# A change to a kernel

A Trainium2 kernel in Tile. Each change is traced through the code before it is run; then its result is given, and at the end why.

## The inputs

From the reference program:

~~~python
kernel_name = 'mk_gnn_resnorm_d1_gnn_r16_4ca5b6'
~~~

The reference program's inputs, by name, type and shape:

~~~text
x: float32 [3125, 768]
src: int32 [53125]
dst: int32 [53125]
edge_type_3: int32 [53125]
L0_gnn_W1: float32 [3, 768, 768]
L0_gnn_q1: float32 [768, 4]
L0_gnn_k1: float32 [768, 4]
L0_gnn_b1: float32 [768]
L0_gnn_W2: float32 [3, 768, 768]
L0_gnn_q2: float32 [768, 1]
L0_gnn_k2: float32 [768, 1]
L0_gnn_b2: float32 [768]
~~~

## The kernel

This version passes the check below. Parts that the changes do not touch are left out, as marked.

~~~python
from bisect import bisect_right
from contextlib import ExitStack
import concourse.bass as bass
import concourse.tile as tile
from concourse import mybir
from concourse._compat import with_exitstack
from concourse.masks import make_identity
F32 = mybir.dt.float32
F32R = mybir.dt.float32r
F16 = mybir.dt.float16
BF = mybir.dt.bfloat16
I32 = mybir.dt.int32
AF = mybir.ActivationFunctionType
ALU = mybir.AluOpType
AX = mybir.AxisListType
ENG = mybir.EngineType
PSUM = bass.MemoryType.PSUM
DRAM = bass.MemoryType.DRAM
P = 128
NEG_SLOPE = 0.2
EPS = 1e-16
LN_EPS = 1e-5
# ... lines 23 to 28 stand in the diff
        self.engine, self.cycles, self.done = engine, 0, []
    def add(self, i, to, moving):
        n = 1
        for k in to.shape[1:]:
            n *= k
        if moving.dtype == F32:
            n *= 4
            if to.shape[0] <= 32:
                n //= 4
        self.cycles += max(n, 64)
        self.done.append((self.cycles, i.ins.name))
        return i
    def matmul(self, to, weights, moving, **more):
        return self.add(self.engine.matmul(to, weights, moving, **more), to, moving)
    def transpose(self, to, a, unit):
        return self.add(self.engine.transpose(to, a, unit), to, a)
    def before(self, cycles):
        i = bisect_right(self.done, (cycles, "~"))
        return self.done[i - 1][1] if i else None
def _index(ap):
    return bass.IndirectOffsetOnAxis(ap=ap, axis=0)
SL = 17
CAP = SL * P
SLF = 14
FRONT = 256
BACK = CAP + P + 256
WINDOW = ((0,), (0,), (0,), (0, 1), (0, 1), (1,), (1,), (1,), (1, 2), (1, 2), (2,), (2,), (2, 3), (2, 3), (3,), (3,),
          (3,))
NARROW = ((0,), (0, 1), (0, 1), (1, 2), (1, 2), (2,), (2, 3), (3,), (3, 4), (3, 4), (4, 5), (4, 5), (5, 6), (5, 6),
          (6, 7), (6, 7), (7,))
WHOLE = 2
CUT = 8
STEPS2 = {"first": (8.4, 9, 9.05, 11.3, 11.35, 17.4),
          "second": (16.35, 17.5, 17.55, 19.8, 19.85, 25.9),
          "f": (-4, 5),
          "marks": 3,
          "h": (26.1, 26.45, 28.4, 28.5, 34.52, 34.6, 34.62),
          "d": ((37, 38.5, 16), (43.2, 45.2, 20), (45.5, 47, 16), (51.7, 53.7, 20)),
          "second0": (13.3, 13.35, 13.4, 13.5, 13.6, 13.65),
          "sums0": (13.45, 13.55),
          "busy": ((0.3, 40), (9.02, 12)),
          "copy": 0.1,
          "tail": 1,
          "move": 3.3,
          "warm": (9, 6),
          "w2": 17.05}
# ... lines 75 to 81 stand in the diff
          "d": ((19.5, 22.5, 7), (22.8, 26.2, 5)),
          "y": (26.6, 26.7, 26.8, 29.5, 29.6),
          "x": 30}
@with_exitstack
def kernel_body(
    ctx: ExitStack,
    tc: tile.TileContext,
    x: bass.AP,
    x_t: bass.AP,
    w1_t: bass.AP,
    src: bass.AP,
    dst: bass.AP,
    etype: bass.AP,
    layers,
    out: bass.AP,
):
    nc = tc.nc
    N, D = x.shape
    R = layers[0]["W"].shape[0]
    E = src.shape[0]
    NB = (N + P - 1) // P
    NP = NB * P
    DT = D // P
    HALF = D // 2
    l1, l2 = layers
    H1 = l1["H"]
    F1 = D // H1
    EP = 125
    ET = E // EP
    assert EP * ET == E and D % P == 0 and H1 == 4 and l2["H"] == 1 and R == 3
    RW = D + 4
    HW = RW // 2
    EARLY = 6
    GB = NB - 4
    NX = 14
    CW = F1 + 1
    LL = FRONT + E + BACK
    NK = (NB - 1) * SL + SLF
    V, S, G, T = nc.vector, nc.scalar, nc.gpsimd, Counted(nc.tensor)
    OOB = float(1 << 20)
    dram = ctx.enter_context(tc.tile_pool(name="fdram", bufs=1, space=DRAM))
    keep = ctx.enter_context(tc.tile_pool(name="keep", bufs=1))
    first_rows = {0: 0, 1: 1, 2: 2}
    ed_d = dram.tile([4, LL], F32, name="ed_d")
    dr_d = dram.tile([1, LL], BF, name="dr_d")
    tab1 = dram.tile([NP * R, RW], F32, name="ftab1")
    tab2 = dram.tile([NP * R, RW], F32, name="ftab2")
    xb_d = dram.tile([NP + P, D], F32, name="xb_d")
    q1_d = dram.tile([NP + P, H1 * R * 3], BF, name="q1_d")
    w2_d = dram.tile([R * DT * P, 2 * D], F32, name="w2_d")
    ident = keep.tile([P, P], F32, name="fident")
    make_identity(nc, ident)
    row = keep.tile([P, P], F32, name="frow")
    G.iota(row, pattern=[[1, P]], base=0, channel_multiplier=0, allow_small_or_imprecise_dtypes=True)
    col = keep.tile([P, 1], F32, name="fcol")
    G.iota(col, pattern=[[0, 1]], base=0, channel_multiplier=1, allow_small_or_imprecise_dtypes=True)
    rel3 = keep.tile([P, R, 3], F32, name="rel3")
    for r in range(R):
        V.memset(rel3[:, r, :], float(r))
    starts = keep.tile([1, 3, 32], I32, name="starts")
    V.memset(starts, 0)
    n_all = keep.tile([P, NB + 1], F32, name="n_all")
# ... lines 144 to 170 left out
    class Buffers:
        def __init__(self, more):
            w = [("W", i) for i in range(R * DT)]
            self.waiting = w[:DT] + [("x", b) for b in range(2)]
            for m in range(DT // 2, R * DT // 2):
                self.waiting += w[2 * m:2 * m + 2] + [("T", 2 * m), ("T", 2 * m + 1)]
# ... lines 177 to 214 left out
    def prepare(work, pools, wide, half):
# ... lines 216 to 234 left out
        V.tensor_scalar(dB, di, BIG, None, op0=ALU.mult)
# ... lines 236 to 246 left out
        V.scalar_tensor_tensor(rx, si, float(R), ti, op0=ALU.mult, op1=ALU.add)
# ... lines 248 to 270 left out
        V.tensor_tensor(junk, dB, win[:, REACH:ET + REACH], op=ALU.is_equal)
# ... lines 272 to 280 left out
        T.matmul(pc[:1, :2], ones, cnt, start=True, stop=True)
        V.tensor_copy(bad, pc[:1, :2])
        yield
    def times(to, a, parts):
        for f in range(DT // 2):
            for i, t in enumerate(parts):
                for c in range(2):
                    o = 32 * (2 * i + c)
                    T.matmul(to[o:o + 32, :P], a[:, DT // 2 * i + f, :], t[:, f, c * P:(c + 1) * P], start=(f == 0),
# ... lines 290 to 293 left out
    def weights_kq(buf, work, psum, kqr, kqs, split, piece, rows_out, more):
        V.memset(kqs, 0.0)
        V.tensor_copy(kqs[:, :, 0:8], kqr.rearrange("p t s h -> p t (s h)"))
        def warm(n):
            bank = psum.tile([P, 512], F32, name="bank", bufs=2)
            for _ in range(n):
                T.matmul(bank[:, :P], ident, ident, start=True, stop=True)
        parts = {}
        def turn(m):
            r, t = divmod(2 * m, DT)
            made = parts[m] = []
            if r == 0:
                for i in range(2):
                    pt = psum.tile([P, 2, 512], F32, name="pt", bufs=2)
                    for c in range(2):
                        for f in range(DT // 2):
                            T.transpose(pt[:, c, f * P:(f + 1) * P], buf["W", 2 * m + c][:, (3 * i + f) * P:(3 * i + f + 1) * P],
                                        ident)
                    made.append(pt)
            for i in range(2):
# ... lines 314 to 319 left out
                else:
                    made.append(buf["T", 2 * m + i].rearrange("p (f n) -> p f n", f=DT // 2))
            for c in (range(2) if m != 2 else (1, 0)):
                i = 2 * m + c
                hi, lo = (w[:, :, :F1] for w in heads(t + c, r))
                own = buf["W", i].rearrange("p (h f) -> p h f", h=H1)
                S.copy(hi, own)
                (V if i % 3 == 2 else G).tensor_sub(lo, own, hi.bitcast(F32))
                if i == 5:
                    split(0)
                buf.free("W", i)
        prod = {}
        def product(m):
            r, t = divmod(2 * m, DT)
            pk = psum.tile([P, 512], F32, name="bank", bufs=2)
            times(pk, kqs, parts.pop(m))
            if r > 0:
                for i in range(2):
                    buf.free("T", 2 * m + i)
            sm = work.tile([P, P], F32, name="sm", bufs=2)
            S.copy(sm, pk[:, :P])
            prod[m] = r, t, sm
        def place(r, t, sm):
            pb = psum.tile([P, 2, 512], F32, name="pt", bufs=2)
            T.transpose(pb[:, 0, :P], sm, ident)
            parts = pb[:, 0, :P].rearrange("p (g k) -> p g k", g=4)[:, :, :8]
            g = work.tile([P, 2, 8], F32, name="g16", bufs=2)
            V.tensor_copy(g, parts[:, 2:4])
            w = pb[:, 1, :16].rearrange("p (c k) -> p c k", c=2)
            V.tensor_add(w, g, parts[:, 0:2])
            k, o = divmod(r, WHOLE)
            for a, (hi, lo) in ((w[:, :, :H1], [m[:, t:t + 2, o * RW + F1:(o + 1) * RW:CW] for m in weights[k]]),
                                (w[:, :, H1:], [m[:, t:t + 2, RW + r:WB:R] for m in weights[1]])):
                V.tensor_copy(hi, a)
                V.tensor_sub(lo, a, hi.bitcast(F32))
        def placed(m):
            place(*prod.pop(m))
        warm(STEPS2["warm"][0])
        turn(0)
        turn(1)
        product(0)
        warm(STEPS2["warm"][1])
        turn(2)
        product(1)
        warm(STEPS2["warm"][1])
        placed(0)
        product(2)
        placed(1)
        placed(2)
        split(1)
        for r in range(1, R):
            m = 3 * r
            for j in range(4):
                piece()
                rows_out(1)
                if j < 3:
                    turn(m + j)
                    product(m + j)
                if j > 0:
                    placed(m + j - 1)
                if r == 1:
                    more(1)
    def base(b):
        return SLF + (b - 1) * SL if b else 0
    def slots(b):
        return SL if b else SLF
# ... lines 386 to 391 stand in the diff
        if b in first_rows:
            i = rfirst[:, first_rows[b]]
        return G.indirect_dma_start(out=to, out_offset=None, in_=tab, in_offset=_index(i[:, j:j + 1]),
                                    bounds_check=NP * R - 1, oob_is_err=False)
    reached = {}
    whole_dep = mybir.DependencyInfo(mybir.DependencyClass.Sync, mybir.DependencyReason.DATA)
    def paced(i, stage, b, j, ahead, waits=True):
        if j == 0:
            reached[stage, b] = T.cycles
        if waits and (stage, b - 1) in reached and b > 1:
            a, e = reached[stage, b - 1], reached[stage, b]
            name = T.before((e if ahead < 0 else a) + (j + ahead) * (e - a) / SL)
            tc.add_manual_dep(i.ins, name, whole_dep, reason="the gathers keep the pace of the products")
    def start(b, into):
        if b == 0:
            return 0
        if b not in into:
            into[b] = nc.sync.value_load(starts[0:1, 0, b:b + 1], min_val=0, max_val=E)
        return into[b]
    def nodes(b, t):
        if b == 0:
            return t[0:P]
        return t[bass.ds(nc.sync.value_load(starts[0:1, 1, b:b + 1], min_val=0, max_val=N), P)]
    def at(t, rw, off, ap, s):
        c = t[rw:rw + 1, bass.ds(s + (FRONT + off), 1)]
        return bass.AP(tensor=c.tensor, offset=c.offset, ap=ap)
    a_st = {}
    edge_rows = []
    c_st = {}
    xs = {}
    def c_load(work, b):
        r0 = start(b, regs)
        n = slots(b)
        nx = work.tile([P, 1], F32, name="nx", bufs=1)
        nc.sync.dma_start(nx, at(ed_d, 1, n * P, [[0, P], [1, 1]], r0))
        dw = work.tile([SL, P], F32, name="dw", bufs=1)
        nc.sync.dma_start(dw[:n], at(ed_d, 1, 0, [[P, n], [1, P]], r0))
        c_st[b] = nx, dw
    def a_load(pre, b):
        s = a_st[b] = {}
        r0 = start(b, regs)
        s["T"] = edge_rows[b % 2]
        nc.sync.dma_start(s["T"][:3 * SL], at(ed_d, 0, 0, [[LL, 3], [P, SL], [1, P]], r0))
    def s_load(b, parts):
        s = a_st[b]
        r0 = start(b, regs)
        s["sT"] = []
        a = 0
        for t in parts:
            n = min(t.shape[-1] // P, SL - a)
            nc.sync.dma_start(t[:, :n * P], at(dr_d, 0, a * P, [[0, P], [1, n * P]], r0))
            s["sT"] += [t[:, i * P:(i + 1) * P] for i in range(n)]
            a += n
        s["parts"] = [t[:, :t.shape[-1] // P * P] for t in parts]
    def q_at(b):
        a_st[b]["at"] = nodes(b, q1_d)
    def q_load(b, to):
        a_st[b]["q"] = to
        nc.sync.dma_start(to, a_st[b].pop("at"))
    def feature_rows(t):
        if t < H1:
            return [(0, t * F1, P)]
# ... lines 454 to 460 left out
        to, n = ((D, 4), (RW + D, 2))[c]
# ... lines 462 to 465 left out
    def d_products(groups, due):
        turns = 0
        for b, p in groups:
# ... lines 469 to 472 left out
            for t in range(DT):
                for s, w in ((0, 0), (0, 1), (1, 0)):
                    T.matmul(po[:, :n], xt[b][:, s, t, :], weights[k][w][:, t, f:f + n], start=(i == 0),
# ... lines 476 to 481 left out
        to = tab1[b * P * R:(b + 1) * P * R, :].rearrange("(p r) f -> p r f", r=R)
# ... lines 483 to 497 left out
    def phase1(pre, work, psum, left, due, more):
# ... lines 499 to 503 left out
        def a_index(b):
            s = st[b]
            t = s["pi"] = work.tile([P, 64], F32, name="pi", bufs=2)
            for i in range(2):
                for j in range(4):
                    V.transpose(t[32 * j:32 * j + 32, 32 * i:32 * i + 32],
                                s["T"][32 * i:32 * i + 32, 32 * j:32 * j + 32])
# ... lines 511 to 548 left out
            more = work.tile([1, 2], F32, name="more", bufs=1)
# ... lines 550 to 574 left out
        def a_q2(b):
# ... lines 576 to 579 left out
            for j in range(SL):
                T.matmul(pq[:, j // hs, (j % hs) * nq:(j % hs + 1) * nq], s["sT"][j],
# ... lines 582 to 642 left out
            ev.setdefault(n, []).append((f, a))
        TAIL = 6 * (GB - 1)
        S0 = 10
        when(8, pad_rows)
        for b in range(NB):
            c = S0 + 5 * b
            when(c - 3 if b else S0 - 1, c_load, work, b)
            when(c - 2 if b else S0 - 1, a_load, pre, b)
            when(c + 1, a_index, b)
            when(c + 2, a_index2, b)
            when(c + 1, c_next, b)
            q = max(c + 1, 6 * b + 2)
            if b < GB:
                k = (q, q, q, q + 3, q + 3, q + 4, q + 5)
            else:
                q = max(c + 2, 6 * GB + 4 + 2 * (b - GB))
                e = 6 * NB - 5 + b - GB
                k = (q, 6 * NB - 14 + b - GB, 6 * NB - 5, q + 5, e, e, e)
            for n, f in zip(k, (s_load1, q_at, q_load1, a_q, a_oh, a_q2, a_q3)):
                when(n, f, b)
            if b > 1:
                t, e = {2: (2, 4), 3: (3, 10), GB: (TAIL - 8, TAIL - 3), GB + 1: (TAIL - 7, TAIL), GB + 2: (TAIL - 6, TAIL - 2), GB + 3: (TAIL - 5, TAIL - 1)}.get(
                    b, (6 * b - 11, 6 * b - 8))
                if b > 2:
                    when(t, d_load, b)
                when(e, d_split, b)
            when(5 * b + 2, p_load, b)
            when(5 * b + 5, p_plus, b)
        when(S0 + 5 * NB, a_last)
        for i in range(R * DT):
            when(6 * (2 + i), w_load, i)
            when(6 * (2 + i) + 2, w_split, i)
        for p, (r, f, n) in enumerate(((0, 0, HW), (0, HW, D - HW), (1, 0, HW), (1, HW, D - HW))):
            when(TAIL + 4 * p + 5, second_weights, r, f, n)
        for c in range(2):
            when(TAIL + 10 + 8 * c, second_kq, c)
        for n in range(2, max(max(ev), 6 * NB) + 1):
            if n < 10:
                more(2)
            for f, a in ev.get(n, ()):
                f(*a)
            next(left, None)
            while len(due) > (n < 6 * NB - EARLY - 1):
                d_row(outs[len(outs_used) % len(outs)], work, *due.pop(0))
                outs_used.append(0)
    def w2_rows():
        return extra.rearrange("p n f -> p (n f)")[:, :DT * D].rearrange("p (t f) -> p t f", t=DT)
    def w2_load(i):
        t, p = divmod(64 * i, P)
        nc.sync.dma_start(w2_rows()[p:p + 64, t], l2["W"][WHOLE, 64 * i:64 * i + 64, :])
    def phase2(work, psum):
        bias1 = work.tile([P, F1], F32, name="fbias1", bufs=1)
        def bias_load():
            for h in range(H1):
                nc.sync.dma_start(bias1[32 * h:32 * h + 32],
                                  l1["b"][None, h * F1:(h + 1) * F1].to_broadcast([32, F1]))
        ring = [(shared, i) for i in range(9)] + [(extra, i) for i in range(NX)]
        banks[:] = [psum.tile([P, 512], F32, name=f"po{i}", bufs=1) for i in range(2)]
        rows = [work.tile([P, RW], F32, name=f"r2_{i}", bufs=1) for i in range(WHOLE)]
        tails = [work.tile([P, 4], F32, name=f"t2_{i}", bufs=1) for i in range(2)]
        for t in [t[:, D:] for t in rows] + tails:
# ... lines 704 to 710 stand in the diff
        landed = {}
        def row_at(k):
            t, i = ring[k % len(ring)]
            return t[:, i, :]
        def gather(k):
            b, j = slot(k)
            i = gather_rows(row_at(k), tab1, b, j)
            paced(i, 2, b, j, -5.5)
            landed[b, j] = i.ins.name
        def part(b, u):
            return (0, CUT) if u == 0 else (CUT, slots(b))
        def places(b, u):
            r = range(*part(b, u))
            return [(j, WINDOW[j][0]) for j in r] + [(j, WINDOW[j][1]) for j in r if len(WINDOW[j]) > 1]
        def f_load(b, u):
            a, e = part(b, u)
            f = st["f", b, u] = exbuf.tile([H1 * (SL - CUT), W3 + 1], F32, name="f", bufs=2)
            nc.sync.dma_start(f[:H1 * (e - a)], at(ed_d, 3, a * P - REACH - 1, [[P, e - a], [0, H1], [1, W3 + 1]],
                                                   start(b, regs)))
        def alpha(b, u):
            if u == 0:
                st["a", b] = work.tile([P, SL, H1], F32, name="a", bufs=2)
            a = st["a", b]
            i, e = (0, CUT + 1) if u == 0 else (CUT + 1, slots(b))
            for i_, e_, g in stretches(ring, lambda j: base(b) + j, i, e):
                key = g.rearrange("p n (h f) -> p n h f", h=H1)[:, :, :, F1]
# ... lines 737 to 749 stand in the diff
            pa, f = st["pa", b, u], st.pop(("f", b, u))[:n]
            F = work.tile([H1 * (SL - CUT), W3], F32, name="F", bufs=1)[:n]
            V.tensor_tensor_scan(F, f[:, 0:W3], pa[:n, P - REACH:2 * P + REACH], -3e38, op0=ALU.add, op1=ALU.max)
            B = work.tile([H1 * (SL - CUT), P + REACH], F32, name="B", bufs=1)[:n]
            V.tensor_tensor_scan(B[:, ::-1], f[:, REACH + 1:W3 + 1][:, ::-1], F[:, REACH:][:, ::-1], -3e38,
                                 op0=ALU.add, op1=ALU.max)
            e = st["e", b, u] = work.tile([H1 * (SL - CUT), P], F32, name="e", bufs=2)[:n]
            V.tensor_sub(e, pa[:n, P:2 * P], B[:, :P])
            S.activation(e, e, AF.Exp)
        def back(b, u):
            e = st.pop(("e", b, u))
            n = e.shape[0]
            T.transpose(st["pa", b, u][:, 3 * P:3 * P + n], e, ident[:n, :n])
        def marks(b):
            o = st["marks", b] = work.tile([P, 24, 32], F32, name="marks", bufs=1)
            n = 0
            for u in range(2):
                at_ = places(b, u)
                i = 0
                while i < len(at_):
                    e, (j, t) = i, at_[i]
                    while e < len(at_) and at_[e] == (j + e - i, t):
                        e += 1
                    V.tensor_tensor(o[:, n + i:n + e, :], row[:, None, 32 * t:32 * t + 32].to_broadcast([P, e - i, 32]),
                                    dl[:, b, j:j + e - i, None].to_broadcast([P, e - i, 32]), op=ALU.is_equal)
                    i = e
                n += len(at_)
        def weigh(b, u):
            a, e_ = part(b, u)
            n = H1 * (e_ - a)
            sel = st["sel", b, u] = work.tile([P, 13, H1, 32], F32, name="sel", bufs=2)
            p = st.pop(("pa", b, u))[:, 3 * P:3 * P + n].rearrange("p (j h) -> p j h", h=H1)
            at_ = places(b, u)
            off = u * len(places(b, 0))
            i = 0
            while i < len(at_):
                e, j = i, at_[i][0]
                while e < len(at_) and at_[e][0] == j + e - i:
                    e += 1
                V.tensor_tensor(sel[:, i:e], st["marks", b][:, off + i:off + e, None, :].to_broadcast([P, e - i, H1, 32]),
                                p[:, j - a:j - a + e - i, :, None].to_broadcast([P, e - i, H1, 32]), op=ALU.mult)
                i = e
        def sums(b, u, part=None):
            if u == 0 and part != 1:
                blk[b] = {"acc": [None, None]}
            acc = blk[b]["acc"]
            every = sorted(places(b, 0)) + sorted(places(b, 1))
            mine = places(b, u)
            sel = st["sel", b, u]
            n = (len(mine) + 1) // 2
            for j, t in sorted(mine)[{None: slice(None), 0: slice(n), 1: slice(n, None)}[part]]:
                c = t // 2
                own = [x for x in every if x[1] // 2 == c]
                if (j, t) == own[0]:
                    acc[c] = psum.tile([P, 512], F32, name=f"acc{c}", bufs=1)
                last = [x for x in every if x[1] == t][-1]
                for h in range(H1):
                    i_ = T.matmul(acc[c][32 * h:32 * h + 32, t % 2 * CW:(t % 2 + 1) * CW], sel[:, mine.index((j, t)), h, :],
                                  row_at(base(b) + j)[:, h * CW:(h + 1) * CW], start=((j, t) == own[0]),
                                  stop=((j, t) == last), skip_group_check=True)
                    tc.declare_no_dep(i_.ins, landed[b, j], reason="the ones of this slot wait for its rows")
# ... lines 811 to 841 left out
        def busy(n):
            po = banks[0]
            for _ in range(n):
                T.matmul(po[:, :P], ident, ident, start=True, stop=True)
        def turned(s, c):
            for t in range(4):
                T.transpose(s["pt"][:, c, t * P:(t + 1) * P], s["y"][:, t, c * P:(c + 1) * P], ident)
# ... lines 849 to 890 left out
        def d_products(b):
            s = blk[b]
            hT = s["hT"]
            for p, (f, n) in enumerate(PIECES2):
                po = s["po", p] = banks[p % 2]
                i = 0
                for t in range(DT):
                    for k, w in ((0, 0), (0, 1), (1, 0)):
                        T.matmul(po[:, :n], hT[:, k, t, :], weights[0][w][:, t, f:f + n], start=(i == 0),
# ... lines 900 to 902 left out
        def d_part(b):
# ... lines 904 to 906 left out
            next(s["parts"])
# ... lines 908 to 916 left out
            s = blk[b]
            po = s.pop(("po", p))
            n = D + 1 - HW
            if p == 1:
                t = tails[b % 2]
                V.tensor_copy(t[:, 0:1], po[:, n:n + 1])
                V.tensor_copy(q2f[:, b, 0:2], po[:, n + 1:n + 3])
                nc.sync.dma_start(s["rows"][:, WHOLE, D:], t)
            if p == 3:
                V.tensor_copy(q2f[:, b, 2:3], po[:, n:n + 1])
        ev = []
        def when(k, f, *a):
            ev.append((k, len(ev), f, a))
        when(10, bias_load)
        for k, n in STEPS2["busy"]:
            when(k, busy, n)
        late = 15
        when(base(late), moves)
        for i in range(NB - 1):
            when(base(late) + STEPS2["move"] + i * (NB - 1 - late) * SL / (NB - 2), move, i + 1)
        when(NK + 1, moved_all)
        for b in range(NB):
            at_0 = base(b + 1) - SL
            when(max(at_0 + STEPS2["marks"], 0.5), marks, b)
            for u, name in enumerate(("first", "second")):
                when(max(at_0 + STEPS2["f"][u], 0.1 + 0.1 * u), f_load, b, u)
                for d, f in zip(STEPS2[name], (alpha, turn, scan, back, weigh, sums)):
                    if b > 0:
                        when(at_0 + d, f, b, u)
                if b == 0:
                    for d, f in zip(STEPS2["second0" if u else name], (alpha, turn, scan, back, weigh, sums)):
                        if u == 1 or f is not sums:
                            when(d, f, b, u)
                    if u == 0:
                        for i, d in enumerate(STEPS2["sums0"]):
                            when(d, sums, b, u, i)
            for d, f in zip(STEPS2["h"], (e_y, e_x, e_h, h_row, e_t, e_s, e_s2)):
                when(at_0 + d, f, b)
            n = 0
            for i, (a, e, m) in enumerate(STEPS2["d"]):
                for j in range(m):
                    when(at_0 + a + (e - a) * j / m, d_part, b)
                    n += 1
                    for p in range(4):
                        if n == 18 * (p + 1):
                            when(at_0 + a + (e - a) * j / m + STEPS2["copy"], d_row, b, p)
                            when(at_0 + a + (e - a) * j / m + STEPS2["tail"], d_tail, b, p)
            assert n == 72
        ev += [(k, -1, gather, (k,)) for k in range(NK)]
        ev += [(NK + 12, len(ev) + b, x_load3, (b,)) for b in range(len(xbs))]
        for i in range(D // 64):
            when(base(NB - 1) + STEPS2["w2"] + 0.3 * i, w2_load, i)
        for k, _, f, a in sorted(ev, key=lambda e: e[:2]):
            f(*a)
    def x_load3(b):
        nc.sync.dma_start(xbs[b % len(xbs)], nodes(b, xb_d))
    def phase3(work, psum):
        w2 = w2_rows()
        rows = [w.bitcast(F32).rearrange("p t w -> p (t w)").rearrange("p (n f) -> p n f", f=RW) for w in weights[0]]
        ring = [(t, i) for t in rows for i in range(DT * WA // RW)]
        ring += [(extra, i) for i in range(-(-DT * D // RW), NX)] + [(shared, i) for i in range(len(xbs), 9)]
# ... lines 978 to 984 stand in the diff
        stored = []
        landed = {}
        one = work.tile([P, P], F32, name="one", bufs=1)
        V.memset(one, 1.0)
        def places(b):
            w = [list(x) for x in NARROW[:slots(b)]]
            w[-1] += range(w[-1][-1] + 1, 8)
            return [(j, x[0]) for j, x in enumerate(w)] + [(j, t) for j, x in enumerate(w) for t in x[1:]]
        def runs(b):
            o = places(b)
            a = 0
            while a < len(o):
                e, (j, t) = a, o[a]
                while e < len(o) and o[e] == (j + e - a, t):
                    e += 1
                yield a, e, j, t
                a = e
        def turns(b):
            o = [[x for x in sorted(places(b)) if x[1] // 2 == t] for t in range(4)]
            return [[x[i] for x in o if i < len(x)] for i in range(max(map(len, o)))]
        def row_at(k):
            t, i = ring[k % len(ring)]
            return t[:, i, :]
        near = work.tile([P, NB, SL], F32, name="near", bufs=1)
        V.tensor_single_scalar(near, dl, 255.0, op=ALU.min)
        whole = work.tile([P, 2, NB, SL], F32, name="whole", bufs=1)
        V.tensor_scalar(whole[:, 0], rel, float(WHOLE), 256.0, op0=ALU.is_equal, op1=ALU.mult)
        V.tensor_scalar(whole[:, 1], whole[:, 0], -1.0, 256.0, op0=ALU.mult, op1=ALU.add)
        for u in range(2):
            V.tensor_add(whole[:, u], whole[:, u], near)
        n_places = max(len(places(b)) for b in range(2))
        code = work.tile([P, NB, n_places], F32, name="code", bufs=1)
        for g, b in ((slice(0, 1), 0), (slice(1, NB), 1)):
            for a, e, j, t in runs(b):
                V.tensor_single_scalar(code[:, g, a:e], whole[:, t % 2, g, j:j + e - a], -16.0 * t, op=ALU.add)
        wide = [min(x[0], 6) for x in NARROW]
        asked = work.tile([P, NB, SL], F32, name="asked", bufs=1)
        V.scalar_tensor_tensor(asked, rel, 256.0, near, op0=ALU.mult, op1=ALU.add)
        for j in range(SL):
            if wide[j]:
                V.tensor_single_scalar(asked[:, :, j], asked[:, :, j], -16.0 * wide[j], op=ALU.add)
        span = 32 + 16 * (8 - wide[SLF - 1] - 2)
        node = work.tile([P, R, span], F32, name="node", bufs=1)
        for r in range(R):
            V.tensor_single_scalar(node[:, r], row[:, :span], 256.0 * r, op=ALU.add)
        bank = psum.tile([P, 512], F32, name="bc", bufs=1)
        dense = [psum.tile([P, 512], F32, name=f"D{c}", bufs=1) for c in range(2)]
        cuts = ((0, 512), (512, D - 512))
        wanted = bank[:, 448:480]
        for k in range(2):
            V.tensor_single_scalar(wanted[:, 16 * k:16 * k + 16], row[:, :16], 256.0 * k, op=ALU.add)
        half = work.tile([P, 2], F32, name="half", bufs=1)
        hi = work.tile([P, 1], I32, name="hi", bufs=1)
        V.tensor_copy(hi, col)
        V.tensor_single_scalar(hi, hi, 16, op=ALU.bitwise_and)
        V.tensor_single_scalar(half[:, 1:2], hi, 0.0, op=ALU.is_gt)
        V.tensor_single_scalar(half[:, 0:1], hi, 0.0, op=ALU.is_equal)
        both = [work.tile([P, P], F32, name=f"both{u}", bufs=1) for u in range(2)]
        id4 = ident.rearrange("p (t s i) -> p t s i", s=2, i=16)
        for u in range(2):
            V.memset(both[u], 0.0)
            V.tensor_add(both[u].rearrange("p (t s i) -> p t s i", s=2, i=16)[:, :, u, :], id4[:, :, 0, :],
                         id4[:, :, 1, :])
        def gather(k):
            b, j = slot(k)
            i = gather_rows(row_at(k), tab2, b, j)
            paced(i, 3, b, j, 4, j % 4 == 1)
            landed[b, j] = i.ins.name
        def f_load(b):
            s = blk[b]
            s["f"] = exbuf.tile([H1 * (SL - CUT), W3 + 1], F32, name="f", bufs=2)[:SL]
            nc.sync.dma_start(s["f"], at(ed_d, 3, -REACH - 1, [[P, SL], [1, W3 + 1]], start(b, regs)))
        def a_q(b):
            s = blk[b]
            s["qd"] = work.tile([P, R, P], F32, name="qd", bufs=1)
            for r in range(R):
                S.activation(s["qd"][:, r], ident, AF.Copy, scale=q2f[:, b, r:r + 1])
        def a_q2(b):
            s = blk[b]
            pq = s["pq"] = bank
            T.matmul(pq[:, :R * P], one, s["qd"].rearrange("p r n -> p (r n)"), start=True, stop=True)
        def a_q3(b, a, e):
            s = blk[b]
            if a == 0:
                s["qe"] = work.tile([P, SL], F32, name="qe", bufs=2)
            q = s["pq"][:, :R * P].rearrange("p (r n) -> p r n", r=R)
            for j in range(a, e):
                n = span if (b == 0 and j == SLF - 1) else 32
                n0 = 16 * wide[j]
                junk = work.tile([P, R, span], F32, name="junk", bufs=2)[:, :, :n]
                V.scalar_tensor_tensor(junk, node[:, :, :n], asked[:, b, j:j + 1], q[:, :, n0:n0 + n],
                                       op0=ALU.is_equal, op1=ALU.mult, accum_out=s["qe"][:, j:j + 1])
        def a_alpha(b):
            s = blk[b]
            a = work.tile([P, SL], F32, name="a", bufs=2)
            for i, e, g in stretches(ring, lambda j: base(b) + j, 0, slots(b)):
                V.tensor_add(a[:, i:e], s["qe"][:, i:e], g[:, :, D])
            if slots(b) < SL:
# ... lines 1083 to 1092 stand in the diff
            F = work.tile([SL, W3], F32, name="F", bufs=1)
            V.tensor_tensor_scan(F, f[:, 0:W3], pa[:SL, P - REACH:2 * P + REACH], -3e38, op0=ALU.add, op1=ALU.max)
            B = work.tile([SL, P + REACH], F32, name="B", bufs=1)
            V.tensor_tensor_scan(B[:, ::-1], f[:, REACH + 1:W3 + 1][:, ::-1], F[:, REACH:][:, ::-1], -3e38,
                                 op0=ALU.add, op1=ALU.max)
            s["e"] = work.tile([SL, P], F32, name="e", bufs=2)
            V.tensor_sub(s["e"], pa[:SL, P:2 * P], B[:, :P])
        def a_exp(b):
            e = blk[b]["e"]
            S.activation(e, e, AF.Exp)
        def a_back(b):
            s = blk[b]
            T.transpose(s["pa"][:, 3 * P:3 * P + SL], s["e"], ident[:SL, :SL])
        def marks(b):
            n = len(places(b))
            o = blk[b]["marks"] = work.tile([P, 32, 32], F32, name="marks", bufs=2)
            V.tensor_tensor(o[:, :n], wanted[:, None, :].to_broadcast([P, n, 32]),
                            code[:, b, :n, None].to_broadcast([P, n, 32]), op=ALU.is_equal)
        def weigh(b):
            o = blk[b]["marks"]
            p = blk[b]["pa"][:, 3 * P:3 * P + SL]
            at_ = places(b)
            a = 0
            while a < len(at_):
                e, j = a, at_[a][0]
                while e < len(at_) and at_[e][0] == j + e - a:
                    e += 1
                u = o[:, a:e]
                V.tensor_tensor(u, u, p[:, j:j + e - a, None].to_broadcast([P, e - a, 32]), op=ALU.mult)
                a = e
        def sums(b, i):
            s = blk[b]
            if i == 0:
                s["acc"] = [psum.tile([P, 2, 512], F32, name=f"acc{u}", bufs=1) for u in range(2)]
            at_ = places(b)
            for o in turns(b)[i:i + 1]:
                for c in range(2):
                    for j, w in o:
                        u = w % 2
                        t = w // 2
                        own = [x for x in sorted(at_) if x[1] == w]
                        m = T.matmul(s["acc"][u][32 * t:32 * t + 32, c, :HALF + 2 * c], s["marks"][:, at_.index((j, w)), :],
                                     row_at(base(b) + j)[:, c * HALF:][:, :HALF + 2 * c], start=((j, w) == own[0]),
                                     stop=((j, w) == own[-1]))
                        tc.declare_no_dep(m.ins, landed[b, j], reason="the scores of this slot wait for its rows")
        def r_own(b, c):
            s = blk[b]
            if c == 0:
                s["A"] = work.tile([P, 2, HALF], F32, name="A", bufs=1)
            S.activation(s["A"][:, c], s["acc"][0][:, c, :HALF], AF.Identity, scale=half[:, 1:2])
        def r_other(b, c):
            s = blk[b]
            V.scalar_tensor_tensor(s["A"][:, c], s["acc"][1][:, c, :HALF], half[:, 0:1], s["A"][:, c],
                                   op0=ALU.mult, op1=ALU.add)
        def r_zc(b):
            s = blk[b]
            s["z"] = work.tile([P, 2], F32, name="z", bufs=2)
            for u in range(2):
                V.tensor_copy(s["z"][:, u:u + 1], s["acc"][u][:, 1, HALF + 1:HALF + 2])
        def r_z(b):
            s = blk[b]
            for u in range(2):
                T.matmul(bank[:, 384:385], both[u], s["z"][:, u:u + 1], start=(u == 0), stop=(u == 1))
# ... lines 1156 to 1174 left out
        def r_turn(b, c):
            s = blk[b]
            for t in range(3):
                T.transpose(dense[c][:, t * P:(t + 1) * P], s["A"][:, c, t * P:(t + 1) * P], ident)
# ... lines 1179 to 1190 left out
        def d_part(b):
# ... lines 1192 to 1194 left out
            next(s["parts"])
        def d_products(b):
            s = blk[b]
            for to, (f, n) in zip(dense, cuts):
                if split(b):
                    for i, (a, w) in enumerate(((ATs[0], w2h), (ATs[1], w2h), (ATs[0], w2l))):
                        for t in range(DT):
                            T.matmul(to[:, :n], a[:, t * P:(t + 1) * P], w[t][:, f:f + n], start=(i + t == 0),
# ... lines 1203 to 1205 left out
                for t in range(DT):
                    T.matmul(to[:, :n], s["AT"][:, t * P:(t + 1) * P], w2[:, t, f:f + n], start=(t == 0),
                             stop=(t == DT - 1))
                    yield
        def windows():
            lim = work.tile([P, 2, SL], F32, name="lim", bufs=1)
            for j in range(SL):
                assert {w // 2 for w in NARROW[j]} <= set(WINDOW[j])
# ... lines 1214 to 1226 left out
        def windows2(out_):
            T.matmul(bank[:1, 384:385], out_, rel3[:, 1, 0:1], start=True, stop=True)
# ... lines 1229 to 1258 left out
        def e_out(b):
# ... lines 1260 to 1274 left out
            if b > 0:
                tc.add_manual_dep(i.ins, stored[-1].name, whole_dep, reason="the next group's rows go over this one's")
# ... lines 1277 to 1280 left out
        for b in range(NB):
# ... lines 1282 to 1305 left out
            assert n == 2 * DT * each
# ... lines 1307 to 1317 left out
    with tc.manual_schedule():
        with tc.tile_pool(name="share", bufs=1) as pool:
# ... lines 1320 to 1324 left out
            with tc.tile_pool(name="wbuf", bufs=1) as wbuf:
                weights[0] = [wbuf.tile([P, DT, WA], F32R, name=f"wa{s}") for s in "HL"]
                with tc.tile_pool(name="wrest", bufs=1) as wrest, tc.tile_pool(name="pre", bufs=1) as pre:
# ... lines 1328 to 1333 left out
                    for i in range(2):
                        edge_rows.append(pre.tile([64, P], F32, name=f"T{i}"))
# ... lines 1336 to 1338 left out
                    def more(n):
                        for _ in range(n):
                            next(bits, None)
                    with tc.tile_pool(name="work0", bufs=1) as work, tc.tile_pool(
                        name="psum0", bufs=1, space=PSUM
                    ) as psum:
# ... lines 1345 to 1359 left out
                        weights_kq(buf, work, psum, kqr, kqs, split, lambda: next(left), rows_out, more)
# ... lines 1361 to 1387 left out
):
# ... lines 1389 to 1398 left out
    assert EP * ET == E and D % P == 0
# ... lines 1400 to 1402 left out
    assert GG * GJ == ET
    dram = ctx.enter_context(tc.tile_pool(name="dram", bufs=1, space=DRAM))
    const = ctx.enter_context(tc.tile_pool(name="const", bufs=1))
    wpool = ctx.enter_context(tc.tile_pool(name="wpool", bufs=1))
    ident = const.tile([P, P], F32, name="ident")
    make_identity(nc, ident)
    ident16 = const.tile([P, P], BF, name="ident16")
    nc.vector.tensor_copy(ident16, ident)
    row = const.tile([P, P], F32, name="row")
    nc.gpsimd.iota(row, pattern=[[1, P]], base=0, channel_multiplier=0,
                   allow_small_or_imprecise_dtypes=True)
# ... lines 1414 to 1422 left out
    def load_weights(ly):
        H = ly["H"]
# ... lines 1425 to 1435 left out
    def attention_weights(ly, w, kq, work, psum):
        H = ly["H"]
        for r in range(R):
            for t in range(DT):
                wT = work.tile([P, DT, P], F32, name="wT")
                for g in range(2):
                    pt = psum.tile([P, 512], F32, name="pt")
                    for j in range(3):
                        nc.tensor.transpose(pt[:, j * P:(j + 1) * P], w[:, t, r, g, j * P:(j + 1) * P], ident)
# ... lines 1445 to 1450 left out
    def table_rows(ly, work):
        H = ly["H"]
# ... lines 1453 to 1457 left out
    def dense(ly, block, w, rows, tab, qtab, work, psum, before=None):
        H = ly["H"]
# ... lines 1460 to 1465 left out
        for b in range(NB):
# ... lines 1467 to 1471 left out
            for g in range(2):
                pt = psum.tile([P, 512], F32, name="pt")
                for j in range(3):
                    nc.tensor.transpose(pt[:, j * P:(j + 1) * P], xb[:, (3 * g + j) * P:(3 * g + j + 1) * P], ident)
# ... lines 1476 to 1561 left out
        to = prep.tile([EP, ET], I32, name="to")
        nc.vector.scalar_tensor_tensor(to, lo, float(NS), hi, op0=ALU.mult, op1=ALU.add)
# ... lines 1564 to 1587 left out
        nc.vector.scalar_tensor_tensor(last, sb, float(P), last, op0=ALU.mult, op1=ALU.add)
        nc.vector.tensor_scalar(dest, last, col, None, op0=ALU.add)
        return scattered
    def read_slots(prep, psum, scattered):
# ... lines 1592 to 1596 left out
        for k0 in range(0, NSP, P):
# ... lines 1598 to 1600 left out
            nc.tensor.transpose(pd[:m, :], dl[:, k0:k0 + m], ident)
# ... lines 1602 to 1606 left out
    def edges(ly, tab, qtab, agg, work, psum):
        H = ly["H"]
# ... lines 1609 to 1626 left out
        def scores(k):
            s = st[k]
            al = work.tile([P, H], F32, name="al", bufs=7)
            nc.vector.tensor_add(al, s["g"][:, RW - H:RW], s["q"][:, :H])
            nc.vector.scalar_tensor_tensor(al, al, NEG_SLOPE, al, op0=ALU.mult, op1=ALU.max)
# ... lines 1632 to 1637 left out
            s.update(al=al, sT=sT, pen=pen, sel=sel)
        def by_node(k):
            s = st[k]
            pa = psum.tile([P, H, P], F32, name="pa", bufs=2)
            for h in range(H):
                nc.tensor.matmul(pa[:, h, :], s["al"][:, h:h + 1].to_broadcast([P, P]), ident, is_transpose=True,
                                 start=(h == 0), stop=False, skip_group_check=True)
            nc.tensor.matmul(pa, ident16, s["pen"][:, None, :].to_broadcast([P, H, P]), start=False, stop=True,
                             skip_group_check=True)
            s.update(pa=pa)
        def maxima(k):
            s = st[k]
            tm = work.tile([P, H], F32, name="tm", bufs=2)
            nc.vector.tensor_reduce(tm, s["pa"], AX.X, ALU.max)
# ... lines 1652 to 1665 left out
        def weights(k):
            s = st[k]
            ex = work.tile([P, H], F32, name="ex", bufs=3)
            nc.vector.tensor_sub(ex, s["al"], s["pm"])
# ... lines 1670 to 1720 left out
    def per_node(ly, n, a, plus, work):
        H = ly["H"]
# ... lines 1723 to 1764 left out
    with tc.tile_pool(name="ework", bufs=2) as work, tc.tile_pool(name="epsum", bufs=2, space=PSUM) as psum:
        w2, kq2 = load_weights(l2)
        edges(l1, tab1, qtab1, agg1, work, psum)
    with tc.tile_pool(name="dwork2", bufs=2) as work, tc.tile_pool(name="dpsum2", bufs=2, space=PSUM) as psum:
# ... lines 1769 to 1785 left out
    with tc.tile_pool(name="ework2", bufs=2) as work, tc.tile_pool(name="epsum2", bufs=2, space=PSUM) as psum:
# ... lines 1787 to 1845 left out
~~~

## The check

Each version is built for the chip and then run in the instruction-level simulator with its race detector on. The run must end, and the outputs must be finite and agree with the reference within bounds. A version can fail by a data race, a semaphore race, a deadlock, NaN or inf, wrong values, a read of memory that it has not written, or a refusal by the build. The simulator fills memory that was never written with NaN and refuses most reads of bytes that still belong to an earlier tile. Tile gives a tile its slot at its first write; tiles of one tag take their slots in the order in which the code first writes them, while other ready work may be reordered; a deadlock over slots is found when the kernel is built. The race detector takes semaphore waits and drains, with what follows from them, as order. Queue order serves between TensorE's matmuls and transposes, except in the row-tile case below; on another engine it does not order a compute instruction's write after an earlier compute instruction's read, whatever the distance. It also counts as data races, when nothing orders them, two engines on one PSUM bank and 32-partition quadrant, reads included; two matmuls from different row tiles of one tiling mode into one bank and quadrant; and two Pool instructions in which different Q7 cores both read or both write the same 16 partitions, the cores being counted from each operand's start partition. A wait on an engine's compute instruction covers its earlier compute instructions. Most reads of SBUF or PSUM bytes last written under another tensor's name are refused, padding included.

## Change 1, to the kernel above

~~~diff
--- before.py
+++ after.py
@@ -23,6 +23,7 @@
 BIG = float(2**100)
 NOWHERE = 1 << 13
 REACH = 64
+assert 2 * REACH == P
 GRP = 8
 class Counted:
     def __init__(self, engine):
@@ -75,7 +76,7 @@
 STEPS3 = {"f": -13,
           "marks": -5,
           "q": (-19, -17.27, -3.5, -2),
-          "s": (1.9, 2.2, 2.35, 2.4, 5.6, 5.7, 9.5),
+          "s": (1.9, 3.0, 3.05, 3.1, 5.6, 5.7, 9.5),
           "round": 0.9,
           "r": (16.7, 16.7, 16.72, 16.75, 19.25, 19.3, 16.71, 16.73, 20.5, 20.6),
           "t": (16.74, 16.78),
@@ -386,6 +387,8 @@
     def slot(k):
         return divmod(k - SLF + SL, SL) if k >= SLF else (0, k)
     W3 = P + 2 * REACH
+    def sides(pa):
+        return pa[:, P - REACH:P - REACH + 2 * (P + REACH)].rearrange("n (s f) -> n s f", s=2)[:, ::-1, :REACH]
     regs = {}
     def gather_rows(to, tab, b, j):
         i = ridx[:, b]
@@ -704,7 +707,8 @@
             V.memset(t, 0.0)
             V.memset(t[:, 1:2], 1.0)
         als = [work.tile([P, SL + 2, H1], F32, name=f"al{i}", bufs=1) for i in range(2)]
-        for t in als:
+        near = [work.tile([P, SL, H1], F32, name=f"near{i}", bufs=1) for i in range(2)]
+        for t in als + near:
             V.memset(t, 0.0)
         st = {}
         blk = {}
@@ -737,13 +741,17 @@
                 V.tensor_add(a[:, i_:e_], pall[:, b, i_:e_], key)
                 V.memset(key, 1.0)
             V.scalar_tensor_tensor(als[b % 2][:, 1 + i:1 + e], a[:, i:e], NEG_SLOPE, a[:, i:e], op0=ALU.mult, op1=ALU.max)
+            al, to = als[b % 2], near[b % 2]
+            n = max(i, 1)
+            V.tensor_copy(to[:REACH, n - 1:e - 1], al[:REACH, 1 + n:1 + e])
+            n = min(e, SL - 1)
+            V.tensor_copy(to[P - REACH:, 1 + i:1 + n], al[P - REACH:, 1 + i:1 + n])
         def turn(b, u):
             a, e = part(b, u)
             n = H1 * (e - a)
             pa = st["pa", b, u] = psum.tile([P, 512], F32, name=f"pa{u}", bufs=1)
-            for c in range(3):
-                T.transpose(pa[:n, c * P:(c + 1) * P],
-                            als[b % 2][:, a + c:e + c].rearrange("p j h -> p (j h)"), ident)
+            T.transpose(pa[:n, P:2 * P], als[b % 2][:, 1 + a:1 + e].rearrange("p j h -> p (j h)"), ident)
+            T.transpose(sides(pa[:n]), near[b % 2][:, a:e].rearrange("p j h -> p (j h)"), ident)
         def scan(b, u):
             a, e_ = part(b, u)
             n = H1 * (e_ - a)
@@ -978,7 +986,8 @@
         spare_rows = work.tile([P, 4, RW], F32, name="spare_rows", bufs=1)
         ring += [(spare_rows, i) for i in range(4)]
         als = [work.tile([P, SL + 3], F32, name=f"al2_{i}", bufs=1) for i in range(2)]
-        for t in als:
+        next_to = [work.tile([P, SL], F32, name=f"next{i}", bufs=1) for i in range(2)]
+        for t in als + next_to:
             V.memset(t, 0.0)
         blk = {b: {} for b in range(NB)}
         st = {}
@@ -1083,10 +1092,12 @@
                 V.tensor_copy(a[:, slots(b):], s["qe"][:, slots(b):])
             al = als[b % 2]
             V.scalar_tensor_tensor(al[:, 1:SL + 1], a, NEG_SLOPE, a, op0=ALU.mult, op1=ALU.max)
+            V.tensor_copy(next_to[b % 2][:REACH, :SL - 1], al[:REACH, 2:SL + 1])
+            V.tensor_copy(next_to[b % 2][P - REACH:, 1:], al[P - REACH:, 1:SL])
         def a_turn(b):
             pa = blk[b]["pa"] = psum.tile([P, 512], F32, name="pa", bufs=1)
-            for c in range(3):
-                T.transpose(pa[:SL, c * P:(c + 1) * P], als[b % 2][:, c:c + SL], ident)
+            T.transpose(pa[:SL, P:2 * P], als[b % 2][:, 1:SL + 1], ident)
+            T.transpose(sides(pa[:SL]), next_to[b % 2], ident)
         def a_scan(b):
             s = blk[b]
             pa, f = s["pa"], s["f"]
~~~

### Trace

1. Hunks in order.
   - `assert 2 * REACH == P` is new.
   - `STEPS3["s"]` moves its second to fourth times from 2.2, 2.35, 2.4 to 3.0, 3.05, 3.1.
   - `sides(pa)` is a new view of a PSUM tile.
   - Phase 2 gains `near0`, `near1` of [128, 17, 4] fp32 in `work`, set to zero.
   - `alpha` gains two Vector copies.
   - `turn` goes from three transposes into bank `pa{u}` to two.
   - Phase 3 gains `next0`, `next1` of [128, 17], two copies in `a_alpha`, and two transposes in `a_turn` for three.

2. The assertion: REACH = 64 and P = 128, so 128 == 128 holds.

3. What does `sides` address? The slice is `pa[:, 64:448]`, 384 columns inside a 512-column bank. Splitting by s=2 gives f=192: s=0 starts at column 64, s=1 at 256. After `[:, ::-1, :REACH]` the order is 256..319, then 64..127. The view is [n, 2, 64], with steps -192 and 1. The output's 128 elements in order are the source's partitions 0..127. Partitions 0..63 therefore go to columns 256..319 and partitions 64..127 to 64..127.

4. Which values belong there? In the old code c=2 put `als[..., j+2]`, the next slot, in columns 256..383, of which `scan` reads up to 2P+REACH = 320: its partitions 0..63. c=0 put `als[..., j]`, the previous slot, in 0..127, read from column 64: its partitions 64..127. So `near[:64, j]` must be slot j+1 and `near[64:, j]` slot j-1. The reversal matches that assignment.

5. Phase 2 `alpha`, u=0: i=0, e=9. First n=1: `to[:64, 0:8]` takes `al[:64, 2:10]`, slots 1..8. Then n=min(9,16)=9: `to[64:, 1:10]` takes `al[64:, 1:10]`, slots 0..8. `turn(b,0)` reads `near[:, 0:8]`. Entry 7 needs slot 8 below and slot 6 above, both present; entry 0 above is the memset zero, just as `als[:, 0]` was.

6. u=1 for b>0: i=9, e=17. First n=9: `to[:64, 8:16]` takes `al[:64, 10:18]`, slots 9..16. Then n=16: `to[64:, 10:17]` takes `al[64:, 10:17]`, slots 9..15. `turn(b,1)` reads 8:17. Entry 8 is slot 9 below, slot 7 above (from u=0); entry 9 above is slot 8, also from u=0; entry 16 below is never written after the memset, so zero, as `als[:, 18]` was. Lengths agree in each copy: 8, 9, 8, 7.

7. Block 0, u=1: e=14. Lower half: `to[:64, 8:13]` takes `al[:64, 10:15]`. Upper half: `to[64:, 10:15]` takes `al[64:, 10:15]`. The turn reads 8:14; entry 13 below is still zero, matching `als` index 15, not yet written in that buffer. Could block 2, reusing near0, see leftovers of block 0? It rewrites 0:16 below and 1:17 above, everything but the two permanently zero edges. No stale entry remains.

8. Does reassigning `n` or naming `al, to` harm `alpha`? After the copies the function ends; `a` and `e` are not rebound. `near` in phase 3 is a separate local with another tag, `near`. `next_to` does not hide the builtin `next`, which `d_part` calls.

9. Orders in phase 2. The copies read `al` just written by `scalar_tensor_tensor` on Vector. The Trainium skill's VectorE page says the pipeline drain alone does not make such a read safe; these are Tile-tracked tensors outside any critical section, so the semaphore is generated. Is a later write of `als[0]` at b+2 ordered after the copy's read? The second transpose needs `near`, so it waits for the copies; `scan` on Vector reads `pa` columns written by that transpose and waits for it. Thus Vector has waited beyond its own copies before block b+2. Likewise, overwriting `near` at b+2 comes after the transpose that read it.
   Half overlap: `alpha(b,1)` writes near entries 8:16 and 10:17, while `turn(b,0)` reads 0:8; disjoint.

10. PSUM coverage. The first transpose writes 128..255, the second 64..127 and 256..319. `F` reads `pa[:n, 64:320]`, the subtraction 128:256, and `back` writes 384 upward, read by `weigh`. Columns 0..63 and 320..383 are now unwritten; no printed line reads them. All three ranges lie in one 2 KiB bank. A later transpose's flag clearing touches bits and not data, and nothing accumulates here. The PSUM page's two-slot pairing concerns 1- and 2-byte transposes, whereas this is fp32. Both turn transposes contract over all 128 rows, so they share a row tile, and queue order suffices.

11. Is the operand form legal? The output is [n, 2, 64] with a negative middle step, against a 128-column identity. The partition axis remains dim 0 with n = 32 or 36. The addresses are 4-byte multiples. Reversed access already occurs as `B[:, ::-1]`, though on Vector. PSUM output with 128 elements fits a bank. Whether the builder insists on equal ranks between output and identity is not printed; the Trainium skill does not say. This stays open as a residual risk. `Counted.add` multiplies `to.shape[1:]`: 2*64 = 128, the same count as a flat output.
    The Vector copies use partitions 0..63 and 64..127 with equal input and output starts, one SBUF tensor input each, so the two-input quadrant hang condition is not met.

12. Phase 3: `next_to[:64, 0:16]` takes `al[:64, 2:18]`, slots 1..16; `next_to[64:, 1:17]` takes `al[64:, 1:17]`, slots 0..15. Lengths are 16 and 16. Edge entries are zero from the memset, as `al[:, 18]` and `al[:, 0]` were. For block 0 the slots from 14 on hold what the `qe` copy gave before, the same data as in the old transposes. `a_scan` reads columns 64:320 for all 17 rows; all are written. The scan again ties Vector behind the second transpose.

13. The moved times: turn 3.0, scan 3.05, exp 3.1; back 5.6 and weigh 5.7 stay. Their mutual order is unchanged, and alpha at 1.9 still precedes. `pa` has one buffer; the previous block's weigh was at 5.7-17 = -11.3, and its sums read `marks`, not `pa`. The `f` tile with two buffers is loaded at -13 and again for the next block at 4, after the scan at 3.05. Moving later crosses previous-block dense work (19.5-17 = 2.5 onward), which uses `D0` and `D1`, not `pa`. The loop that emits it is left out.

14. Pacing: fewer transposes change `T.cycles`, so `T.before` names other instructions, but always already emitted ones; a gather cannot depend forward. Should the name move, row order still comes from Tile's tracking. The `declare_no_dep` calls rest on the alpha path: sums need `sel`, which needs the transposes, which need `alpha`, whose `key` read waits for the gathered rows. In phase 2 `alpha(b,0)`, and for u=1 `alpha(b,0)` together with `alpha(b,1)`, still covers each slot used in `turn(b,u)`, directly through `als[1+a:1+e]`. Phase 3 likewise keeps `g[:, :, D]` feeding `al`.

15. Space: near adds 2*272 = 544 bytes per partition in phase 2, next 2*68 = 136 in phase 3, before padding. Totals cannot be formed from the printed lines.

16. Weighing: values, edge zeros, coverage and orders all close. The riskiest access is the reversed split output of `T.transpose(sides(pa[:n]), ...)`; `F`'s read of `pa[:n, P - REACH:2 * P + REACH]` finds every column written, in the right order. What remains is an unseen shape rule or a tight pool. A pass is forecast.

Verdict before the run: it passes the check (chance of passing: 80 in 100).

### Result

The version passed the check. It also gave the right result on a Trainium2 chip.

## Why change 1 passed

A near version failed with a data race:

~~~text
PsumBankConflict: PSUM bank conflict (core 0): PE WRITE(pa0_6314) and the earlier PE WRITE(pa0_6314) both use PSUM bank 2, partitions 0-31, and nothing orders them: the earlier instruction is PE instruction #3766 and engine PE is only synchronized with PE instructions through #3725. PSUM collision: two Tensor Engine matmuls from different row tiles (stationary operands at SBUF partitions 64 and 0, tiling mode 64x128) write the same PSUM bank quadrant (partitions 0-31 and 0-31) without ordering. The PE array runs different row tiles of one tiling mode concurrently; on trn2 this is NRT error 1004 (PSUM_COLLISION) at 4 or more fp32 columns per matmul and silently wrong sums at 1-2 columns.
[cut]
~~~

From that version to this one (the hunks that bear on the fault; 3 others are left out):

~~~diff
--- before.py
+++ after.py
@@ -387,6 +388,6 @@
         return divmod(k - SLF + SL, SL) if k >= SLF else (0, k)
     W3 = P + 2 * REACH
-    def reached_cols():
-        return (P - REACH, range(P - REACH, P)), (P, range(P)), (2 * P, range(REACH))
+    def sides(pa):
+        return pa[:, P - REACH:P - REACH + 2 * (P + REACH)].rearrange("n (s f) -> n s f", s=2)[:, ::-1, :REACH]
     regs = {}
     def gather_rows(to, tab, b, j):
@@ -740,12 +742,15 @@
                 V.memset(key, 1.0)
             V.scalar_tensor_tensor(als[b % 2][:, 1 + i:1 + e], a[:, i:e], NEG_SLOPE, a[:, i:e], op0=ALU.mult, op1=ALU.max)
+            al, to = als[b % 2], near[b % 2]
+            n = max(i, 1)
+            V.tensor_copy(to[:REACH, n - 1:e - 1], al[:REACH, 1 + n:1 + e])
+            n = min(e, SL - 1)
+            V.tensor_copy(to[P - REACH:, 1 + i:1 + n], al[P - REACH:, 1 + i:1 + n])
         def turn(b, u):
             a, e = part(b, u)
             n = H1 * (e - a)
             pa = st["pa", b, u] = psum.tile([P, 512], F32, name=f"pa{u}", bufs=1)
-            for f, p in reached_cols():
-                c = f // P
-                T.transpose(pa[:n, f:f + len(p)], als[b % 2][p.start:p.stop, a + c:e + c].rearrange("p j h -> p (j h)"),
-                            ident[p.start:p.stop, p.start:p.stop])
+            T.transpose(pa[:n, P:2 * P], als[b % 2][:, 1 + a:1 + e].rearrange("p j h -> p (j h)"), ident)
+            T.transpose(sides(pa[:n]), near[b % 2][:, a:e].rearrange("p j h -> p (j h)"), ident)
         def scan(b, u):
             a, e_ = part(b, u)
@@ -1087,10 +1093,10 @@
             al = als[b % 2]
             V.scalar_tensor_tensor(al[:, 1:SL + 1], a, NEG_SLOPE, a, op0=ALU.mult, op1=ALU.max)
+            V.tensor_copy(next_to[b % 2][:REACH, :SL - 1], al[:REACH, 2:SL + 1])
+            V.tensor_copy(next_to[b % 2][P - REACH:, 1:], al[P - REACH:, 1:SL])
         def a_turn(b):
             pa = blk[b]["pa"] = psum.tile([P, 512], F32, name="pa", bufs=1)
-            for f, p in reached_cols():
-                c = f // P
-                T.transpose(pa[:SL, f:f + len(p)], als[b % 2][p.start:p.stop, c:c + SL],
-                            ident[p.start:p.stop, p.start:p.stop])
+            T.transpose(pa[:SL, P:2 * P], als[b % 2][:, 1:SL + 1], ident)
+            T.transpose(sides(pa[:SL]), next_to[b % 2], ident)
         def a_scan(b):
             s = blk[b]
~~~

The change needs only 64 source partitions from the previous slot and 64 from the next. The obvious form transposes each half separately. The near version did this with `als[b % 2][p.start:p.stop, ...]`, where p is 64..127 for the first strip and 0..63 for the third, both into `pa`.

Its message names two PE writes of `pa0_6314`, in bank 2, partitions 0-31, with stationary operands at partitions 64 and 0 in mode 64x128. Those are the two half-height transposes of phase 2's `turn`. The full-height one between them did not count as ordering for the checker.

The rule is in the message and in the Trainium skill's PSUM page: different row tiles of one tiling mode may not write one bank and quadrant unordered. Queue order does not serve there.

This version packs both halves on all 128 partitions with Vector copies into `near`. It then issues `T.transpose(sides(pa[:n]), near[b % 2][:, a:e]..., ident)`, so both transposes of `turn` span all rows and no two half-height row tiles arise there. The later transpose in `back` also writes `pa`, but it reads `e`, which `scan` computes from the columns that `turn` wrote, so it is ordered behind them. `a_turn` does the same with `next_to`.

`sides` puts partitions 0..63 in columns 256..319 and 64..127 in 64..127, exactly what `scan` reads around 128..255. The simulator run and the chip result both confirm that output form.

The trace in hindsight. Step 10 decided it: both transposes "contract over all 128 rows, so they share a row tile, and queue order suffices". Steps 3 to 7 and 12 close the values.

One count is false. Step 11 says "n = 32 or 36"; block 0's second part has 14 - 8 = 6 slots, so n = 24, and phase 3 uses 17 rows. Nothing rests on it.

Step 11 left open whether the builder accepts a split, reversed output against a flat identity, and step 15 could not sum the pools. The result settles both. Step 13 rested partly on the left-out emission loop of phase 3, and the run shows the new times work.

To carry over. When transposes into one PSUM bank are narrowed to save work, check the start partition and row count of each stationary operand. Halves starting at partitions 0 and 64 are different row tiles and, in one tiling mode and writing one bank and quadrant, need an order beyond the TensorE queue, whereas full-height operands do not.
